# A change to a kernel

A Trainium2 kernel in raw Bass. Each change is traced through the code before it is run; then its result is given, and at the end why.

## The inputs

From the reference program:

~~~python
kernel_name = 'mk_prb_d1_jaxref_r8_0dc7c0'
_drawn_inputs = setup_inputs
def setup_inputs(seed: int=0):
    np.random.seed(seed)
    _w = jnp.asarray
    def _L0_attn_setup():
        import jax, jax.numpy as jnp
        import numpy as np
        HEADS = 16
        DIM_HEAD = 64
        RMS_EPS = 1e-12
        key = jax.random.key(seed)
        k1, k2, k3 = jax.random.split(key, 3)
        b, n, dim = (2, 256, 128)
        dim_inner = HEADS * DIM_HEAD
        x = jax.random.normal(k1, (b, n, dim), dtype=jnp.float32)
        gamma = jnp.ones((dim,), dtype=jnp.float32)
        w_qkv = jax.random.normal(k2, (dim, 3 * dim_inner), dtype=jnp.float32) * dim ** (-0.5)
        w_out = jax.random.normal(k3, (dim_inner, dim), dtype=jnp.float32) * dim_inner ** (-0.5)
        return {'x': x, 'gamma': gamma, 'w_qkv': w_qkv, 'w_out': w_out}
    _L0_attn_in = _L0_attn_setup()
    def _L0_ffn_setup():
        import jax, jax.numpy as jnp
        import numpy as np
        B, S, D, F, E = (2, 256, 128, 512, 8)
        LN_EPS = 1e-05
        def _layer_norm(x, gamma, beta):
            mu = jnp.mean(x, axis=-1, keepdims=True)
            var = jnp.mean(jnp.square(x - mu), axis=-1, keepdims=True)
            return (x - mu) * jax.lax.rsqrt(var + LN_EPS) * gamma + beta
        key = jax.random.key(seed)
        ks = jax.random.split(key, 8)
        def xavier(k, shape):
            fan_in, fan_out = (shape[-1], shape[-2])
            a = jnp.sqrt(6.0 / (fan_in + fan_out))
            return jax.random.uniform(k, shape, jnp.float32, -a, a)
        return {'tgt': jax.random.normal(ks[0], (B, S, D), jnp.float32), 'Wr': xavier(ks[1], (E, D)), 'br': jnp.zeros((E,), jnp.float32), 'W1': xavier(ks[2], (E, F, D)), 'b1': jnp.zeros((E, F), jnp.float32), 'W2': xavier(ks[3], (E, D, F)), 'b2': jnp.zeros((E, D), jnp.float32), 'gamma': jnp.ones((D,), jnp.float32), 'beta': jnp.zeros((D,), jnp.float32)}
    _L0_ffn_in = _L0_ffn_setup()
    _d = {'L0_attn_x': _L0_attn_in['x'], 'L0_attn_gamma': _L0_attn_in['gamma'], 'L0_attn_w_qkv': _L0_attn_in['w_qkv'], 'L0_attn_w_out': _L0_attn_in['w_out'], 'L0_ffn_Wr': _L0_ffn_in['Wr'], 'L0_ffn_br': _L0_ffn_in['br'], 'L0_ffn_W1': _L0_ffn_in['W1'], 'L0_ffn_b1': _L0_ffn_in['b1'], 'L0_ffn_W2': _L0_ffn_in['W2'], 'L0_ffn_b2': _L0_ffn_in['b2'], 'L0_ffn_gamma': _L0_ffn_in['gamma'], 'L0_ffn_beta': _L0_ffn_in['beta']}
    _x0 = _d['L0_attn_x']
    _d['L0_attn_x'] = jax.random.normal(jax.random.fold_in(jax.random.key(seed), 1), (4, 1024, 128), dtype=_x0.dtype)
    del _x0
    return _d
def setup_inputs(seed=0):
    import zlib
    import numpy as np
    out = dict(_drawn_inputs(seed))
    spreads = {'L0_attn_gamma': (1.0, 0.2),
     'L0_ffn_br': (0.0, 0.1),
     'L0_ffn_b1': (0.0, 0.1),
     'L0_ffn_b2': (0.0, 0.1),
     'L0_ffn_gamma': (1.0, 0.2),
     'L0_ffn_beta': (0.0, 0.1)}
    factors = {}
    for name, (base, spread) in spreads.items():
        noise = np.random.default_rng([zlib.crc32(name.encode()), seed]).standard_normal(out[name].shape)
        drawn = base * np.exp(spread * noise) if base else spread * noise
        out[name] = jnp.asarray(drawn.astype(out[name].dtype))
    for name, factor in factors.items():
        out[name] = (out[name] * factor).astype(out[name].dtype)
    return out
~~~

## The kernel

This version passes the check below. Parts that the changes do not touch are left out, as marked.

~~~python
from contextlib import ExitStack
import concourse.bass as bass
from concourse import mybir
ALU = mybir.AluOpType
ACT = mybir.ActivationFunctionType
AX_X = mybir.AxisListType.X
F32 = mybir.dt.float32
F32R = mybir.dt.float32r
BF16 = mybir.dt.bfloat16
I32 = mybir.dt.int32
U32 = mybir.dt.uint32
P = 128
BANK = 512
LN_EPS = 1e-5
RMS_EPS = 1e-12
TINY = 1e-30
MASKED = -1e30
def attention_and_experts(nc, x, attn_gamma, w_qkv, w_out, w_router, b_router,
                          w1, b1, w2, b2, ffn_gamma, ffn_beta, out):
    BATCH, SEQ, D = x.shape
    EXPERTS, FF, _ = w1.shape
    HEAD = 64
    HEADS = w_out.shape[0] // HEAD
    PAIRS = HEADS // 2
    TILES = SEQ // P
    ALL_TILES = BATCH * TILES
    HALVES = SEQ // BANK
    GROUP = BANK // P
    GROUPS = ALL_TILES // GROUP
    FT = FF // P
    SCALE = float(HEAD) ** -0.5
# ... lines 32 to 34 left out
    with ExitStack() as whole:
        def sb(ctx, name, shape, dt=F32):
            return ctx.enter_context(nc.sbuf_tensor(name, shape, dt))
        def ps(ctx, name, shape, dt=F32):
            return ctx.enter_context(nc.psum_tensor(name, shape, dt))
        def sem(name):
            return whole.enter_context(nc.semaphore(name))
# ... lines 42 to 50 left out
        REGIONS = 2
        RT = ALL_TILES // REGIONS
        REGION = 2 * RT + EXPERTS - 1
        SORTED = REGIONS * REGION
        sorted_x = nc.dram_tensor("sorted_x", [SORTED * P, D], F32).ap()
        sorted_y = nc.dram_tensor("sorted_y", [SORTED * P, D], F32).ap()
# ... lines 57 to 87 left out
        def rsqrt_guess(dve, v, y, t):
            yield dve.tensor_scalar(t.bitcast(I32), v.bitcast(I32), 1, None, ALU.logical_shift_right)
            yield dve.tensor_scalar(y.bitcast(I32), t.bitcast(I32), -1.0, float(0x5F3759DF), ALU.mult, ALU.add)
        def newton(dve, v, y, t):
            yield dve.tensor_tensor(t, y, y, ALU.mult)
            yield dve.scalar_tensor_tensor(out=t, in0=t, scalar=-0.5, in1=v, op0=ALU.mult, op1=ALU.mult)
            yield dve.scalar_tensor_tensor(out=y, in0=t, scalar=1.5, in1=y, op0=ALU.add, op1=ALU.mult)
        with ExitStack() as ph1:
            LOAD = 3
            RESULTS = 3
# ... lines 98 to 115 left out
            before = sb(ph1, "before", [P, EXPERTS, EXPERTS])
# ... lines 117 to 140 left out
            base = sb(ph1, "base", [P, EXPERTS])
            ends = sb(ph1, "ends", [P, EXPERTS])
            small = sb(ph1, "small", [P, EXPERTS, EXPERTS])
            slot = sb(ph1, "slot", [P, RT, EXPERTS])
# ... lines 145 to 182 left out
            def tbank_counts(n):
                return tbank[:, n * P:(n + 1) * P].rearrange("p (t e) -> p t e", e=EXPERTS)
            def freed(u):
                return u // 4 + 1
            UNROLL = 2 * LOAD
            FIRST = 3
            LOOPS = (SORTED - FIRST - 1) // UNROLL
            def expert_steps(eng, step):
                for j in range(FIRST):
                    step(j, j, None)
                with eng.Fori(0, LOOPS) as i:
                    for k in range(UNROLL):
                        step(i * UNROLL + (FIRST + k), FIRST + k, i)
                for j in range(FIRST + LOOPS * UNROLL, SORTED + 3):
                    step(j, j, None)
            def has(j, i, tile):
                return i is not None or 0 <= j + tile < SORTED
            def expert_of(eng, tile):
                return eng.value_load(tile_expert[0:1, bass.ds(tile, 1)], min_val=0, max_val=EXPERTS - 1)
            def times(k, i, ring):
                n = k // ring
                return n if i is None else i * (UNROLL // ring) + n
            with nc.Block() as block:
                @block.sync
                def _(sp):
                    for b in range(BATCH):
                        sp.dma_start(acc[:, b * TILES:(b + 1) * TILES],
                                     x_tiles[:, b * TILES:(b + 1) * TILES]).then_inc(x_loaded[b], 16)
                    sp.wait_ge(set_up, 1)
                    flat = sorted_x.rearrange("(p a) d -> p (a d)", p=P)
                    width = SORTED * P // 13
                    for i in range(13):
                        sp.dma_start(flat[:, i * width:(i + 1) * width], zeros[:]).then_inc(zeroed, 16)
                    src = sorted_x.rearrange("(j p) d -> p j d", p=P)
                    def load(m, slot):
                        sp.wait_ge(rows_turned, m * LOAD + 1)
                        sp.dma_start(rows[:, slot], src[:, bass.ds(m * LOAD, LOAD)]).then_inc(rows_loaded[slot], 16)
                    sp.wait_ge(turned, units.index(("w2", 1)) + 1)
                    loads = REGION // LOAD
                    for r in range(REGIONS):
                        sp.wait_ge(scattered[r], 16 * 2 * RT)
                        m = r * loads
                        if m % 2:
                            load(m, 1)
                            m += 1
                        rounds = ((r + 1) * loads - m) // 2
                        with sp.Fori(0, rounds) as i:
                            for slot in range(2):
                                load(i * 2 + (m + slot), slot)
                        if m + 2 * rounds < (r + 1) * loads:
                            load(m + 2 * rounds, 0)
                @block.gpsimd
                def _(pool):
                    pool.memset(zeros[:], 0.0).then_inc(set_up, 1)
                    pool.memset(ident[:], 1.0)
                    pool.memset(ones[:], 1.0)
                    pool.memset(earlier[:], 1.0)
                    pool.memset(restart[:], 1.0)
                    pool.iota(tile_no_int[:], [[1, REGION]], base=0, channel_multiplier=0)
                    pool.memset(before[:], 1.0).then_inc(set_up, 1)
                    pool.wait_ge(set_up, 2)
                    pool.memset(restart[:, :, 0:1], 0.0)
                    pool.affine_select(out=ident[:], in_=ident[:], pattern=[[1, P]], compare_op=ALU.is_equal,
                                       fill=0.0, base=0, channel_multiplier=-1).then_inc(set_up, 1)
                    pool.affine_select(out=earlier[:], in_=earlier[:], pattern=[[1, P]], compare_op=ALU.is_gt,
                                       fill=0.0, base=0, channel_multiplier=-1).then_inc(set_up, 1)
                    pool.affine_select(out=before[:], in_=before[:], pattern=[[1, EXPERTS], [-1, EXPERTS]],
                                       compare_op=ALU.is_gt, fill=0.0, base=0,
                                       channel_multiplier=0).then_inc(set_up, 1)
                    pool.tensor_copy(tile_no[:], tile_no_int[:]).then_inc(set_up, 1)
                    pool.wait_ge(zeroed, 16 * 13)
                    for r in range(REGIONS):
                        pool.wait_ge(slots_ready, r + 1)
                        for t in range(r * RT, (r + 1) * RT):
                            for n in range(2):
                                pool.indirect_dma_start(
                                    sorted_x, bass.IndirectOffsetOnAxis(ap=slots[:, n, t:t + 1], axis=0),
                                    xn[:, t], None).then_inc(scattered[r], 16)
                @block.scalar
                def _(act):
# ... lines 263 to 269 left out
                    for i in range(2):
                        act.dma_start(w1_raw[:, i * half:(i + 1) * half],
                                      w1_src[:, i * half:(i + 1) * half]).then_inc(w1_loaded[i], 16)
                    act.dma_start(w2_raw[:], w2.rearrange("e d f -> d e f")).then_inc(w2_loaded, 16)
                    act.dma_start(b2_all[:], b2.partition_broadcast(P)).then_inc(small_loaded, 16)
                    def normed(b):
                        act.wait_ge(xn_ready, b + 1)
                        if b >= 2:
                            act.wait_ge(turned, units.index(("n", (b - 1) * per_batch - 1)) + 1)
                        for t in range(TILES):
                            ins = act.activation(nrm[:, b % 2, t], xn[:, b * TILES + t], ACT.Copy,
                                                 scale=nscale[:, b * TILES + t:b * TILES + t + 1])
                        ins.then_inc(nrm_ready, 1)
# ... lines 283 to 304 left out
                    def exponentials(r):
                        act.wait_ge(exp_asked, r + 1)
                        act.activation(two[:, 1], gap[:], ACT.Exp).then_inc(exp_done, 1)
# ... lines 308 to 339 left out
                    def rows_to_hi(j, k):
                        act.wait_ge(rows_turned, j + 1 + (LOAD + 1))
                        act.activation(rowsT_hi[:, k % 2], turned_rows[k % 2], ACT.Copy).then_inc(rows_hi, 1)
# ... lines 343 to 348 left out
                def _(dve):
                    steps = [0]
                    def then(ins):
                        steps[0] += 1
                        ins.then_inc(dve_step, 1)
                        dve.wait_ge(dve_step, steps[0])
# ... lines 355 to 385 left out
                    def lower(u):
# ... lines 387 to 391 left out
                        if kind == "w1":
                            dve.tensor_tensor(w1T_lo[:, n], src[:], w1T_hi[:, n].bitcast(F32),
                                              ALU.subtract).then_inc(bank_free[u % 4], 1)
                        else:
                            cols = slice(n * BANK, (n + 1) * BANK)
                            dve.scalar_tensor_tensor(out=nT_lo[:, cols], in0=src[:], scalar=agamma[:, 0:1],
                                                     in1=nT_hi[:, cols].bitcast(F32), op0=ALU.mult,
                                                     op1=ALU.subtract).then_inc(bank_free[u % 4], 1)
                    def router(r):
                        over = [P, RT, EXPERTS]
# ... lines 402 to 418 left out
                        then(dve.tensor_reduce(two[:], prod[:], AX_X, ALU.add))
                        dve.tensor_tensor(gap[:], two[:, 1], two[:, 0], ALU.subtract).then_inc(exp_asked, 1)
                    def places(r):
                        toks = slice(r * RT, (r + 1) * RT)
# ... lines 423 to 476 left out
                    def rows_to_lo(j, k):
                        dve.wait_ge(rows_hi, j + 1)
                        dve.tensor_tensor(rowsT_lo[:, k % 2], turned_rows[k % 2], rowsT_hi[:, k % 2].bitcast(F32),
                                          ALU.subtract).then_inc(rows_split, 1)
                    def step(j, k, i):
                        if has(j, i, -2):
# ... lines 483 to 498 left out
                def _(pe):
                    def turn(u):
# ... lines 501 to 520 left out
                        else:
                            b = n // per_batch
                            pe.wait_ge(xn_ready if kind == "xn" else nrm_ready, b + 1)
                            for q in range(GROUP):
                                t = n * GROUP + q
# ... lines 526 to 528 left out
                    def logits(g):
                        u = units.index(("xn", g))
                        pe.wait_ge(bank_free[u % 4], freed(u))
                        if g == RT // GROUP:
                            pe.wait_ge(chosen_ready, 1)
                        for q in range(GROUP):
                            ins = pe.matmul(lbank[:, (g * GROUP + q) % RT], xnT[:, g % 2, q * P:(q + 1) * P], wrT[:],
                                            start=True, stop=True)
                        ins.then_inc(logits_done, 1)
                    def count(r):
                        pe.wait_ge(chosen_ready, r + 1)
                        pe.matmul(tbank_counts(0), earlier[:], chosen[:], start=True, stop=True)
                        pe.matmul(tbank_counts(1), ones[:], chosen[:], start=True, stop=True).then_inc(counted, 1)
# ... lines 542 to 568 left out
                    def turn_rows(j, k, i):
                        slot = k // LOAD % 2
                        if k % LOAD == 0:
                            pe.wait_ge(rows_loaded[slot], times(k, i, 2 * LOAD) * 16 + 16)
                        pe.transpose(turned_rows[k % 2], rows[:, slot, k % LOAD], ident[:]).then_inc(rows_turned, 1)
                    def step(j, k, i):
                        if has(j, i, 0):
# ... lines 576 to 607 left out
        qkv_loaded = sem("qkv_loaded")
        wout_loaded = sem("wout_loaded")
        wqk_hi_done = sem("wqk_hi_done")
        wqk_split = sem("wqk_split")
        mask_zeroed = sem("mask_zeroed")
        attn_consts = sem("attn_consts")
        max_scores = sem("max_scores")
        max_taken = sem("max_taken")
        max_split = sem("max_split")
        max_step = sem("max_step")
        misc_ready = sem("misc_ready")
        hi_done = sem("hi_done")
        lo_done = sem("lo_done")
        v_hi_done = sem("v_hi_done")
        v_done = sem("v_done")
        full_split = sem("full_split")
        diag_split = sem("diag_split")
        copies_done = sem("copies_done")
        shift_done = sem("shift_done")
        scores_ready = sem("scores_ready")
        probs_ready = sem("probs_ready")
        diag_masked = sem("diag_masked")
        pv_done = sem("pv_done")
        heads_out = [sem(f"heads_out{i}") for i in range(2)]
        recip_done = sem("recip_done")
        y_added = sem("y_added")
        stored = sem("stored")
        small2_loaded = sem("small2_loaded")
        group_taken = sem("group_taken")
        gathered = sem("gathered")
        x_again = sem("x_again")
        comb_step = sem("comb_step")
        with ExitStack() as ph2:
# ... lines 641 to 646 left out
            RING = 4
            probs = sb(ph2, "probs", [P, RING, BANK])
            p_hi = sb(ph2, "p_hi", [P, RING, BANK], F32R)
            p_lo = sb(ph2, "p_lo", [P, RING, BANK], F32R)
            heads = sb(ph2, "heads", [HEAD + 1, 2, SEQ])
            w_raw = sb(ph2, "w_raw", [P, 3, P])
# ... lines 653 to 663 left out
            two_y = sb(ph2, "two_y", [P, 2 * GROUP, D])
            x_row = sb(ph2, "x_row", [P, GROUP, D])
            gstat = sb(ph2, "gstat", [P, GROUP, 6])
            gmom = sb(ph2, "gmom", [P, GROUP, 2])
            gvar = sb(ph2, "gvar", [P, 3, GROUP])
            gsc = sb(ph2, "gsc", [P, 4, GROUP])
            max_ps = ps(ph2, "max_ps", [P, 2, BANK])
            score_ps = [ps(ph2, f"score_ps{i}", [P, BANK]) for i in range(2)]
            head_ps = ps(ph2, "head_ps", [P, SEQ])
            misc_ps = [ps(ph2, f"misc_ps{i}", [P, BANK]) for i in range(2)]
            chunks = [(half, j, max(half * BANK, j * P))
                      for half, keys in ((0, (0, 3, 1, 2)), (1, (0, 7, 1, 6, 2, 5, 4, 3))) for j in keys]
            LAST = [3, 11]
            CH = len(chunks)
            DIAG = [q0 == j * P for _, j, q0 in chunks]
            LAG = 3
            G = BATCH * 2
            max_parts = [(t, k0) for t in range(TILES) for k0 in range(0, (t + 1) * P, BANK)]
            MAX_AT = list(range(CH))
            assert len(max_parts) == CH and CH % 2 == 0
            PROJECT_AT = [{0: 0, 1: 1, 3: 2, 5: 3}, {1: 4, 5: 5}]
            GATHER_AT = [(1, c) for c in (6, 7, 8, 9, 10, 11)] + [(2, c) for c in (1, 3, 5)]
            COMBINE_AT = [(3, c) for c in (0, 3, 6, 8)] + [(4, c) for c in (0, 3, 6, 8)] + [(5, c) for c in (0, 3, 6)]
            COMBINE_STEPS = 22
            Y_AT = [4, 7, 9]
            y_units = [(0, 3), (3, 3), (6, 2)]
            CUT = 10
            def beside(g, c, last):
                order, at = [], g * CH + c
                final = G if last else 2 * G
                if g < final:
                    order.append(("score", g, c))
                if at >= LAG - 1 and (at - LAG + 1) // CH < final:
                    order.append(("low", (at - LAG + 1) // CH, (at - LAG + 1) % CH))
                if g + 1 < final and c in MAX_AT:
                    order.append(("max", g + 1, MAX_AT.index(c)))
                if c in PROJECT_AT[g % 2] and (g // 2 + 1) * 2 < final:
                    order.append(("project", g // 2 + 1, PROJECT_AT[g % 2][c]))
                if g and g < final and c in Y_AT:
                    order.append(("y", g - 1, Y_AT.index(c)))
                if g + 1 < final and c == 8:
                    order.append(("shift", g + 1, 0))
                if g < final and c == 2:
                    order.append(("shift", g, 1))
                if (g, c) in GATHER_AT:
                    order.append(("gather", GATHER_AT.index((g, c)), 0))
                if (g, c) in COMBINE_AT:
                    order.append(("combine", COMBINE_AT.index((g, c)), 0))
                if g == G - 3 and c == 10 and not last:
                    order.append(("weights", 0, 0))
                if at >= LAG:
                    order.append(("pv", (at - LAG) // CH, (at - LAG) % CH))
                return order
            def numbered(order, n):
                out_ = []
                for o in order:
                    misc = o[0] in ("project", "shift", "y")
                    out_.append((*o, n if misc else None))
                    n += misc
                return out_
            def misc_units(order):
                return [o[:3] for o in order if o[-1] is not None]
            before_loop = ([("project", 0, n) for n in range(6)] + [("max", 0, m) for m in range(len(max_parts))]
                           + [("shift", 0, 0)])
# ... lines 728 to 730 left out
            first_units = misc_units(before_loop)
            MISC0 = len(first_units)
            def plan(last):
                order = []
                for at in range(CUT, G * CH + (LAG if last else CUT)):
                    order += beside(at // CH, at % CH, last)
                if last:
                    order += [("y", G - 1, n) for n in range(len(y_units))]
                return numbered(order, MISC0)
            MISC = len(misc_units(plan(False)))
            assert MISC % 2 == 0
            def n_max(hp, g, m):
                return hp * (G * len(max_parts)) + (g * len(max_parts) + m)
            def n_chunk(hp, g, c):
                return hp * (G * CH) + (g * CH + c)
            def n_diag(hp, g, c):
                return hp * (G * sum(DIAG)) + (g * sum(DIAG) + sum(DIAG[:c]))
            def n_full(hp, g, c):
                return hp * (G * (CH - sum(DIAG))) + (g * (CH - sum(DIAG)) + c - sum(DIAG[:c]))
            def n_misc(hp, u):
                return hp * MISC + u
            def n_half(hp, g, half):
                return hp * (G * 2) + (g * 2 + half)
            def n_y(hp, g, n):
                return hp * (G * len(y_units)) + (g * len(y_units) + n)
            def n_batch(hp, p):
                return hp * BATCH + p
            def run(walk, eng):
                walk(0, before_loop, False)
                with eng.Fori(0, PAIRS - 1) as hp:
                    walk(hp, plan(False), False)
                walk(PAIRS - 1, plan(True), True)
            with nc.Block() as block:
                @block.sync
                def _(sp):
                    def weights(hp):
                        src = w_qkv.rearrange("d (s h c) -> d s h c", s=3, c=P)
                        sp.dma_start(w_raw[:], src[:, :, bass.ds(hp, 1)].rearrange("d s h c -> d (s h) c")
                                     ).then_inc(qkv_loaded, 16)
                    def out_weights(hp):
                        src = w_out.rearrange("(h s c) d -> c h s d", s=2, c=HEAD)
                        sp.dma_start(wo[0:HEAD, :, 0:D], src[:, bass.ds(hp, 1)].rearrange("c h s d -> c (h s) d")
                                     ).then_inc(wout_loaded, 16)
                    def copies(hp, p):
                        i = p % 2
                        sp.wait_ge(hi_done, n_batch(hp, p) * 8 + 8)
                        for s in range(2):
                            k_hi, q_hi = k_a[i][s][0:HEAD, :].bitcast(F32), q_a[i][s][0:HEAD, :].bitcast(F32)
                            sp.dma_start(k_a[i][s][HEAD:P, :].bitcast(F32), k_hi).then_inc(copies_done, 16)
                            sp.dma_start(q_b[i][s][0:HEAD, :].bitcast(F32), q_hi).then_inc(copies_done, 16)
                    weights(0)
                    sp.dma_start(fgamma[:], ffn_gamma.partition_broadcast(P)).then_inc(small2_loaded, 16)
                    sp.dma_start(fbeta[:], ffn_beta.partition_broadcast(P)).then_inc(small2_loaded, 16)
                    sp.wait_ge(attn_consts, 2)
                    out_weights(0)
                    def walk(hp, order, last):
                        for o in order:
                            if o[0] == "project" and o[2] == 3:
                                copies(hp, o[1])
                            if o[0] == "gather" and o[1] == 0:
                                sp.wait_ge(group_taken, hp + 1)
                                sp.dma_start(x_row[:], x_tiles[:, bass.ds(hp * GROUP, GROUP)]).then_inc(x_again, 16)
                            if o[0] == "project" and o[1] == BATCH - 1 and o[2] == 5 and not last:
                                sp.wait_ge(misc_ready, n_misc(hp, o[3]) + 1)
                                weights(hp + 1)
                            if o[0] == "y" and o[1:3] == (G - 1, len(y_units) - 1) and not last:
                                sp.wait_ge(misc_ready, n_misc(hp, o[3]) + 1)
                                out_weights(hp + 1)
                        if last:
                            sp.wait_ge(comb_step, PAIRS * COMBINE_STEPS)
                            for p in range(BATCH):
                                sp.wait_ge(y_added, n_y(hp, 2 * p + 1, len(y_units) - 1) + 2)
                                sp.dma_start(out_tiles[:, p * TILES:(p + 1) * TILES],
                                             acc[:, p * TILES:(p + 1) * TILES]).then_inc(stored, 16)
                            sp.wait_ge(stored, 16 * BATCH)
                    run(walk, sp)
                @block.gpsimd
                def _(pool):
                    pool.memset(wo[:], 0.0).then_inc(mask_zeroed, 1)
                    pool.memset(mask[:], 0.0).then_inc(mask_zeroed, 1)
                    for i in range(2):
                        pool.memset(v_hi[i][:, :, :, HEAD:HEAD + 1].bitcast(F32), 1.0).then_inc(mask_zeroed, 1)
                    pool.wait_ge(mask_zeroed, 4)
                    tri = mask[:, SEQ - P:SEQ]
                    pool.affine_select(out=tri, in_=tri, pattern=[[-1, P]], compare_op=ALU.is_ge, fill=MASKED,
                                       base=0, channel_multiplier=1).then_inc(attn_consts, 1)
                    pool.wait_ge(attn_consts, 1)
                    pool.memset(wo[HEAD:HEAD + 1, :, D:D + 1], 1.0).then_inc(attn_consts, 1)
                    n = 2
                    for i in range(2):
                        for s in range(2):
                            pool.wait_ge(attn_consts, n)
                            pool.memset(k_b[i][s][HEAD:HEAD + 2, :].bitcast(F32), 1.0).then_inc(attn_consts, 1)
                            n += 1
                    pool.wait_ge(attn_consts, n)
                    def walk(hp, order, last):
                        for o in order:
                            if o[0] == "gather" and o[1]:
                                n = o[1] - 1
                                pool.wait_ge(group_taken, hp + 1)
                                pool.sem_inc(waited, 1)
                                pool.indirect_dma_start(
                                    two_y[:, n], None, sorted_y,
                                    bass.IndirectOffsetOnAxis(ap=places[:, n:n + 1], axis=0)).then_inc(gathered, 16)
                            if o[0] != "score":
                                continue
                            _, g, c, _ = o
                            slot = (g * CH + c) % RING
                            pool.wait_ge(probs_ready, n_chunk(hp, g, c) + 1 + 2)
                            if DIAG[c]:
                                pool.sem_inc(waited, 1)
                                for tile in (probs[:, slot, 0:P], p_hi[:, slot, 0:P].bitcast(F32)):
                                    out_tile = p_hi[:, slot, 0:P] if tile.tensor.name == "p_hi" else tile
                                    ins = pool.affine_select(out=out_tile, in_=tile, pattern=[[1, P]],
                                                             compare_op=ALU.is_ge, fill=0.0, base=0,
                                                             channel_multiplier=-1)
                                ins.then_inc(diag_masked, 1)
                            else:
                                pool.tensor_tensor(p_lo[:, slot], probs[:, slot], p_hi[:, slot].bitcast(F32),
                                                   ALU.subtract).then_inc(full_split, 1)
                    run(walk, pool)
                @block.scalar
                def _(act):
                    act.sem_inc(probs_ready, 2)
                    act.sem_inc(heads_out[0], 1)
                    act.sem_inc(heads_out[1], 1)
                    def w_hi(hp):
                        act.wait_ge(qkv_loaded, hp * 16 + 16)
                        act.activation(wqk_hi[:], w_raw[:, 0:2], ACT.Copy).then_inc(wqk_hi_done, 1)
                    def project(hp, p, n, u):
                        i = p % 2
                        act.wait_ge(misc_ready, n_misc(hp, u) + 1)
                        src = misc_ps[u % 2]
                        if n < 4:
                            dst, cols = (q_a, k_a)[n // 2][i], slice(n % 2 * BANK, (n % 2 + 1) * BANK)
                            for s in range(2):
                                act.activation(dst[s][0:HEAD, cols], src[s * HEAD:(s + 1) * HEAD, :],
                                               ACT.Copy).then_inc(hi_done, 1)
                        else:
                            t = (n - 4) * GROUP
                            act.activation(v_hi[i][:, t:t + GROUP, :, 0:HEAD],
                                           src[:].rearrange("p (t s c) -> p t s c", s=2, c=HEAD),
                                           ACT.Copy).then_inc(v_hi_done, 1)
                    def shifts(hp, g, half, u):
                        act.wait_ge(misc_ready, n_misc(hp, u) + 1)
                        dst = q_b[g // 2 % 2][g % 2]
                        act.activation(dst[HEAD:HEAD + 2, half * BANK:(half + 1) * BANK], misc_ps[u % 2][0:2, :],
                                       ACT.Copy).then_inc(shift_done, 1)
                    w_hi(0)
                    def walk(hp, order, last):
                        for o in order:
                            kind, g, c, u = o
                            if kind == "score":
                                half, j, q0 = chunks[c]
                                width = (half + 1) * BANK - q0
                                act.wait_ge(scores_ready, n_chunk(hp, g, c) + 1)
                                act.wait_ge(pv_done, n_chunk(hp, g, c) + 1)
                                for p in (probs, p_hi):
                                    ins = act.activation(p[:, (g * CH + c) % RING, 0:width],
                                                         score_ps[(g * CH + c) % 2][:, 0:width], ACT.Exp,
                                                         scale=SCALE)
                                ins.then_inc(probs_ready, 1)
                            elif kind == "project":
                                project(hp, g, c, u)
                            elif kind == "weights":
                                w_hi(hp + 1)
                            elif kind == "shift":
                                shifts(hp, g, c, u)
                            elif kind == "pv" and c in LAST:
                                half = LAST.index(c)
                                cols = slice(half * BANK, (half + 1) * BANK)
                                act.wait_ge(pv_done, n_chunk(hp, g, c) + 1 + RING)
                                act.activation(heads[:, g % 2, cols], head_ps[0:HEAD + 1, cols],
                                               ACT.Copy).then_inc(heads_out[half], 1)
                    run(walk, act)
                @block.vector
                def _(dve):
                    def w_lo(hp):
                        dve.wait_ge(wqk_hi_done, hp + 1)
                        dve.tensor_tensor(wqk_lo[:], w_raw[:, 0:2], wqk_hi[:].bitcast(F32),
                                          ALU.subtract).then_inc(wqk_split, 1)
                    def project(hp, p, n, u):
                        i = p % 2
                        if n >= 4:
                            t = (n - 4) * GROUP
                            dve.wait_ge(v_hi_done, n_batch(hp, p) * 2 + (n - 3))
                            dve.tensor_tensor(v_lo[i][:, t:t + GROUP],
                                              misc_ps[u % 2][:].rearrange("p (t s c) -> p t s c", s=2, c=HEAD),
                                              v_hi[i][:, t:t + GROUP, :, 0:HEAD].bitcast(F32),
                                              ALU.subtract).then_inc(v_done, 1)
                            return
                        cols = slice(n % 2 * BANK, (n % 2 + 1) * BANK)
# ... lines 923 to 929 left out
                    def maximum(hp, g, m):
# ... lines 931 to 941 left out
                        if (t, k0) in ((3, 0), (7, BANK)):
# ... lines 943 to 948 left out
                            dve.tensor_scalar(shift[:, g % 2, rows, 0], top, -1.0, None,
                                              ALU.mult).then_inc(max_step, 1)
                            dve.wait_ge(max_step, hp * (G * 3) + (g * 3 + 1 + 2 * half))
                            dve.scalar_tensor_tensor(out=shift[:, g % 2, rows, 1], in0=top,
                                                     scalar=-1.0, in1=shift[:, g % 2, rows, 0].bitcast(F32),
                                                     op0=ALU.mult, op1=ALU.subtract).then_inc(max_split, 1)
                    steps = [0]
                    def then(hp, ins):
                        steps[0] += 1
                        ins.then_inc(comb_step, 1)
                        dve.wait_ge(comb_step, hp * COMBINE_STEPS + steps[0])
                        dve.sem_inc(waited, 1)
                    def combine(hp, part):
                        toks, over = bass.ds(hp * GROUP, GROUP), [P, GROUP, D]
                        if part == 0:
                            steps[0] = 0
                            dve.wait_ge(x_again, hp * 16 + 16)
                            dve.tensor_copy(gsc[:, 0], mean[:, toks])
                            dve.tensor_copy(gsc[:, 1], rstd[:, toks])
                            then(hp, dve.tensor_copy(gsc[:, 2:4], weights[:, :, toks]))
                            for q in range(GROUP):
                                ins = dve.tensor_scalar(x_row[:, q], x_row[:, q], gsc[:, 0, q:q + 1],
                                                        gsc[:, 1, q:q + 1], ALU.subtract, ALU.mult)
                            then(hp, ins)
                        elif part in (1, 2):
                            if part == 1:
                                dve.wait_ge(gathered, hp * (16 * 2 * GROUP) + 16 * 2 * GROUP)
                            for q in range(GROUP):
                                ins = dve.scalar_tensor_tensor(out=x_row[:, q], in0=two_y[:, (part - 1) * GROUP + q],
                                                               scalar=gsc[:, 1 + part, q:q + 1], in1=x_row[:, q],
                                                               op0=ALU.mult, op1=ALU.add)
                            then(hp, ins)
                        elif part == 3:
                            for q in range(GROUP):
                                ins = dve.bn_stats(gstat[:, q], x_row[:, q])
                            then(hp, ins)
                            for q in range(GROUP):
                                ins = dve.bn_aggr(gmom[:, q], gstat[:, q])
                            then(hp, ins)
                            then(hp, dve.tensor_scalar(gvar[:, 0], gmom[:, :, 1], LN_EPS, None, ALU.add))
                        elif part == 4:
                            for ins in rsqrt_guess(dve, gvar[:, 0], gvar[:, 1], gvar[:, 2]):
                                then(hp, ins)
                        elif part in (5, 6, 7):
                            for ins in newton(dve, gvar[:, 0], gvar[:, 1], gvar[:, 2]):
                                then(hp, ins)
                        elif part == 8:
                            for q in range(GROUP):
                                ins = dve.tensor_scalar(x_row[:, q], x_row[:, q], gmom[:, q, 0:1],
                                                        gvar[:, 1, q:q + 1], ALU.subtract, ALU.mult)
                            then(hp, ins)
                        elif part == 9:
                            then(hp, dve.tensor_tensor(x_row[:], x_row[:], fgamma[:].unsqueeze(1).broadcast_to(over),
                                                       ALU.mult))
                        elif part == 10:
                            then(hp, dve.tensor_tensor(x_row[:], x_row[:], fbeta[:].unsqueeze(1).broadcast_to(over),
                                                       ALU.add))
                            group = acc[:, toks]
                            then(hp, dve.tensor_tensor(group, group, x_row[:], ALU.add))
                            assert steps[0] == COMBINE_STEPS
                    def add_y(hp, g, n, u):
                        t0, tiles = y_units[n]
                        src = misc_ps[u % 2][:, 0:tiles * (D + 1)].rearrange("p (t d) -> p t d", t=tiles)
                        dve.wait_ge(misc_ready, n_misc(hp, u) + 1)
                        dve.reciprocal(rden[:, u % 2, 0:tiles], src[:, :, D]).then_inc(recip_done, 1)
                        dve.wait_ge(recip_done, n_y(hp, g, n) + 1)
                        for t in range(tiles):
                            row = acc[:, g // 2 * TILES + t0 + t]
                            ins = dve.scalar_tensor_tensor(out=row, in0=src[:, t, 0:D], scalar=rden[:, u % 2, t:t + 1],
                                                           in1=row, op0=ALU.mult, op1=ALU.add)
                        ins.then_inc(y_added, 1)
# ... lines 1020 to 1024 left out
                    def walk(hp, order, last):
                        for o in order:
                            kind, g, c, u = o
                            if kind == "max":
                                maximum(hp, g, c)
                            elif kind == "project":
                                project(hp, g, c, u)
                            elif kind == "weights":
                                w_lo(hp + 1)
                            elif kind == "y":
                                add_y(hp, g, c, u)
                            elif kind == "gather" and g == 0:
                                dve.tensor_copy(places[:].rearrange("p (n q) -> p n q", n=2),
                                                slots[:, :, bass.ds(hp * GROUP, GROUP)]).then_inc(group_taken, 1)
                            elif kind == "combine":
                                combine(hp, g)
                            elif kind == "low" and DIAG[c]:
                                half, j, q0 = chunks[c]
                                slot, width = (g * CH + c) % RING, (half + 1) * BANK - q0
                                dve.wait_ge(diag_masked, n_diag(hp, g, c) + 1)
                                dve.tensor_tensor(p_lo[:, slot, 0:width], probs[:, slot, 0:width],
                                                  p_hi[:, slot, 0:width].bitcast(F32),
                                                  ALU.subtract).then_inc(diag_split, 1)
                    run(walk, dve)
                @block.tensor
                def _(pe):
                    def misc_read(hp, kind, g, n):
                        if kind == "project" and n < 4:
                            pe.wait_ge(lo_done, n_batch(hp, g) * 4 + (n + 1))
                        elif kind == "project":
                            pe.wait_ge(v_done, n_batch(hp, g) * 2 + (n - 3))
                        elif kind == "shift":
                            pe.wait_ge(shift_done, n_half(hp, g, n) + 1)
                        else:
                            pe.wait_ge(y_added, n_y(hp, g, n) + 2)
                    def misc_bank(hp, u):
                        if u >= 2:
                            misc_read(hp, *units[u - 2])
                        if 0 <= u - MISC0 < 2:
                            kind, g, n = misc_units(plan(False))[u - MISC0 - 2]
                            misc_read(hp, kind, g - (BATCH if kind == "project" else G), n)
                        return misc_ps[u % 2]
                    def project(hp, p, n, u):
                        toks = (p % BATCH) * SEQ
                        dst = misc_bank(hp, u)
                        if n < 4:
# ... lines 1071 to 1076 left out
                            ins = pe.matmul(dst[:], wqk_lo[:, w], nT_hi[:, cols], start=False, stop=True)
                        else:
                            for q in range(GROUP):
                                t0 = toks + ((n - 4) * GROUP + q) * P
# ... lines 1081 to 1083 left out
                    def max_scores_of(hp, g, m):
                        i, s = g // 2 % 2, g % 2
                        t, k0 = max_parts[m]
                        k1 = min((t + 1) * P, k0 + BANK)
                        if m == 0 and s == 0:
                            pe.wait_ge(copies_done, n_batch(hp, g // 2) * 64 + 64)
                            pe.wait_ge(lo_done, n_batch(hp, g // 2) * 4 + 4)
                        if g or m >= 2:
                            pe.wait_ge(max_taken, n_max(hp, g, m) - 1)
                        pe.matmul(max_ps[:, m % 2, 0:k1 - k0], q_a[i][s][:, t * P:(t + 1) * P],
                                  k_a[i][s][:, k0:k1], start=True, stop=True).then_inc(max_scores, 1)
                    def shifts(hp, g, half, u):
                        dst = misc_bank(hp, u)
                        pe.wait_ge(max_split, n_half(hp, g, half) + 1)
                        for q in range(GROUP):
                            ins = pe.transpose(dst[0:2, q * P:(q + 1) * P],
                                               shift[:, g % 2, half * GROUP + q, :].bitcast(F32), ident[:])
                        ins.then_inc(misc_ready, 1)
                    def score(hp, g, c):
                        half, j, q0 = chunks[c]
                        i, s = g // 2 % 2, g % 2
                        dst = score_ps[(g * CH + c) % 2][:, 0:(half + 1) * BANK - q0]
                        keys, qs = slice(j * P, (j + 1) * P), slice(q0, (half + 1) * BANK)
                        pe.wait_ge(probs_ready, n_chunk(hp, g, c) + 1)
                        if j == 0:
                            pe.wait_ge(shift_done, n_half(hp, g, half) + 1)
                        pe.matmul(dst, k_a[i][s][:, keys], q_a[i][s][:, qs], start=True, stop=False)
                        pe.matmul(dst, k_b[i][s][:, keys], q_b[i][s][:, qs], start=False,
                                  stop=True).then_inc(scores_ready, 1)
                    def values(hp, g, c):
                        half, j, q0 = chunks[c]
                        i, s = g // 2 % 2, g % 2
                        width = (half + 1) * BANK - q0
                        if DIAG[c]:
                            pe.wait_ge(diag_split, n_diag(hp, g, c) + 1)
                        else:
                            pe.wait_ge(full_split, n_full(hp, g, c) + 1)
                        if j == 0:
                            pe.wait_ge(heads_out[half], hp * G + (g + 1))
                        if c == 0:
                            pe.wait_ge(v_done, n_batch(hp, g // 2) * 2 + 2)
                        slot, cols = (g * CH + c) % RING, slice(q0, (half + 1) * BANK)
                        pe.matmul(head_ps[0:HEAD + 1, cols], v_hi[i][:, j, s], p_hi[:, slot, 0:width],
                                  start=(j == 0), stop=False)
                        pe.matmul(head_ps[0:HEAD, cols], v_lo[i][:, j, s], p_hi[:, slot, 0:width],
                                  start=False, stop=False)
                        pe.matmul(head_ps[0:HEAD + 1, cols], v_hi[i][:, j, s], p_lo[:, slot, 0:width],
                                  start=False, stop=c in LAST).then_inc(pv_done, 1)
                    def project_out(hp, g, n, u):
                        t0, tiles = y_units[n]
                        dst = misc_bank(hp, u)
                        if n == 0:
# ... lines 1136 to 1139 left out
                        for t in range(tiles):
                            q0 = (t0 + t) * P
                            ins = pe.matmul(dst[:, t * (D + 1):(t + 1) * (D + 1)], heads[:, g % 2, q0:q0 + P],
                                            wo[:, g % 2], start=True, stop=True)
                        ins.then_inc(misc_ready, 1)
                    units = []
                    pe.wait_ge(attn_consts, 6)
                    def walk(hp, order, last):
                        units[:] = first_units + ([] if order is before_loop else misc_units(order))
                        for kind, g, c, u in order:
                            if kind == "score":
# ... lines 1151 to 1162 left out
_INS = ['L0_attn_x', 'L0_attn_gamma', 'L0_attn_w_qkv', 'L0_attn_w_out', 'L0_ffn_Wr', 'L0_ffn_br', 'L0_ffn_W1',
        'L0_ffn_b1', 'L0_ffn_W2', 'L0_ffn_b2', 'L0_ffn_gamma', 'L0_ffn_beta']
_OUTS = [((4, 1024, 128), 'float32')]
def kernel(**inputs):
# ... lines 1167 to 1172 left out
    for name in _INS:
        a = _np.ascontiguousarray(inputs[name])
        arrays[f"in_{name}_dram"] = a
        args.append(nc.dram_tensor(f"in_{name}_dram", a.shape, _mybir.dt.from_np(a.dtype), kind="ExternalInput").ap())
    for i, (shape, dtype) in enumerate(_OUTS):
        dt = _mybir.dt.from_np(_np.dtype(dtype))
        args.append(nc.dram_tensor(f"out_{i}_dram", shape, dt, kind="ExternalOutput").ap())
# ... lines 1180 to 1184 left out
~~~

## The check

Each version is built for the chip and then run in the instruction-level simulator with its race detector on. The run must end, and the outputs must be finite and agree with the reference within bounds. A version can fail by a data race, a semaphore race, a deadlock, NaN or inf, wrong values, a read of memory that it has not written, or a refusal by the build. The simulator fills memory that was never written with NaN and refuses most reads of bytes that still belong to an earlier tile.

## Change 1, to the kernel above

~~~diff
--- before.py
+++ after.py
@@ -620,8 +620,8 @@
         lo_done = sem("lo_done")
         v_hi_done = sem("v_hi_done")
         v_done = sem("v_done")
-        full_split = sem("full_split")
-        diag_split = sem("diag_split")
+        pool_split = sem("pool_split")
+        dve_split = sem("dve_split")
         copies_done = sem("copies_done")
         shift_done = sem("shift_done")
         scores_ready = sem("scores_ready")
@@ -676,6 +676,8 @@
             LAST = [3, 11]
             CH = len(chunks)
             DIAG = [q0 == j * P for _, j, q0 in chunks]
+            WIDTH = [(half + 1) * BANK - q0 for half, _, q0 in chunks]
+            BY_DVE = [DIAG[c] and WIDTH[c] > 2 * P for c in range(CH)]
             LAG = 3
             G = BATCH * 2
             max_parts = [(t, k0) for t in range(TILES) for k0 in range(0, (t + 1) * P, BANK)]
@@ -743,10 +745,10 @@
                 return hp * (G * len(max_parts)) + (g * len(max_parts) + m)
             def n_chunk(hp, g, c):
                 return hp * (G * CH) + (g * CH + c)
-            def n_diag(hp, g, c):
-                return hp * (G * sum(DIAG)) + (g * sum(DIAG) + sum(DIAG[:c]))
-            def n_full(hp, g, c):
-                return hp * (G * (CH - sum(DIAG))) + (g * (CH - sum(DIAG)) + c - sum(DIAG[:c]))
+            def n_dve(hp, g, c):
+                return hp * (G * sum(BY_DVE)) + (g * sum(BY_DVE) + sum(BY_DVE[:c]))
+            def n_pool(hp, g, c):
+                return hp * (G * (CH - sum(BY_DVE))) + (g * (CH - sum(BY_DVE)) + c - sum(BY_DVE[:c]))
             def n_misc(hp, u):
                 return hp * MISC + u
             def n_half(hp, g, half):
@@ -844,10 +846,13 @@
                                     ins = pool.affine_select(out=out_tile, in_=tile, pattern=[[1, P]],
                                                              compare_op=ALU.is_ge, fill=0.0, base=0,
                                                              channel_multiplier=-1)
-                                ins.then_inc(diag_masked, 1)
-                            else:
-                                pool.tensor_tensor(p_lo[:, slot], probs[:, slot], p_hi[:, slot].bitcast(F32),
-                                                   ALU.subtract).then_inc(full_split, 1)
+                                if BY_DVE[c]:
+                                    ins.then_inc(diag_masked, 1)
+                            if not BY_DVE[c]:
+                                w = WIDTH[c]
+                                pool.tensor_tensor(p_lo[:, slot, 0:w], probs[:, slot, 0:w],
+                                                   p_hi[:, slot, 0:w].bitcast(F32),
+                                                   ALU.subtract).then_inc(pool_split, 1)
                     run(walk, pool)
                 @block.scalar
                 def _(act):
@@ -1038,13 +1043,13 @@
                                                 slots[:, :, bass.ds(hp * GROUP, GROUP)]).then_inc(group_taken, 1)
                             elif kind == "combine":
                                 combine(hp, g)
-                            elif kind == "low" and DIAG[c]:
+                            elif kind == "low" and BY_DVE[c]:
                                 half, j, q0 = chunks[c]
                                 slot, width = (g * CH + c) % RING, (half + 1) * BANK - q0
-                                dve.wait_ge(diag_masked, n_diag(hp, g, c) + 1)
+                                dve.wait_ge(diag_masked, n_dve(hp, g, c) + 1)
                                 dve.tensor_tensor(p_lo[:, slot, 0:width], probs[:, slot, 0:width],
                                                   p_hi[:, slot, 0:width].bitcast(F32),
-                                                  ALU.subtract).then_inc(diag_split, 1)
+                                                  ALU.subtract).then_inc(dve_split, 1)
                     run(walk, dve)
                 @block.tensor
                 def _(pe):
@@ -1114,10 +1119,10 @@
                         half, j, q0 = chunks[c]
                         i, s = g // 2 % 2, g % 2
                         width = (half + 1) * BANK - q0
-                        if DIAG[c]:
-                            pe.wait_ge(diag_split, n_diag(hp, g, c) + 1)
+                        if BY_DVE[c]:
+                            pe.wait_ge(dve_split, n_dve(hp, g, c) + 1)
                         else:
-                            pe.wait_ge(full_split, n_full(hp, g, c) + 1)
+                            pe.wait_ge(pool_split, n_pool(hp, g, c) + 1)
                         if j == 0:
                             pe.wait_ge(heads_out[half], hp * G + (g + 1))
                         if c == 0:
~~~

### Trace

1. The diff, hunk by hunk.
   - Semaphores `full_split` and `diag_split` become `pool_split` and `dve_split`; the count is unchanged.
   - Lists `WIDTH` and `BY_DVE` are added.
   - `n_diag` and `n_full` become `n_dve` and `n_pool`, counted over `BY_DVE`.
   - Pool walk: `diag_masked` is incremented only where `BY_DVE[c]`. Where `not BY_DVE[c]`, Pool writes `p_lo[:, slot, 0:w]` from `probs` and `p_hi` and increments `pool_split`.
   - Vector walk: "low" runs only for `BY_DVE[c]`, waits on `n_dve`, and increments `dve_split`.
   - PE `values`: waits on `dve_split` or `pool_split` by `BY_DVE[c]`.

2. The tables by hand. `chunks` holds 12 entries.
   - Half 0, keys 0,3,1,2: q0 = 0,384,128,256, widths 512,128,384,256, all diagonal.
   - Half 1, keys 0,7,1,6,2,5,4,3: q0 = 512,896,512,768,512,640,512,512 and widths 512,128,512,256,512,384,512,512. The diagonal ones are keys 7,6,5,4, at c = 5,7,9,10.
   - `WIDTH > 256` and diagonal gives `BY_DVE` true at c = 0,2,9,10, so 4 per head.
   - Pool takes c = 1,3,5,7 (diagonal, widths 128,256,128,256) and c = 4,6,8,11 (full, width 512), so 8 per head.

3. Do the semaphore counts agree?
   - `n_dve(0,0,c)+1` for c = 0,2,9,10 gives 1,2,3,4. The next head's c = 0 gives 5.
   - `n_pool` at c = 1,3,4,5,6,7,8,11 gives `sum` differences 0..7, so waits 1..8. The next head's c = 1 is 8 + 1 - 1 + 1 = 9.
   - With G = 8, pair hp = 3 begins at 3*64 = 192 for `pool_split` and 3*32 = 96 for `dve_split`.
   - The last chunk, hp = 7, g = 7, c = 11, is 448 + 56 + 7 + 1 = 512 increments. Pool issues one per such chunk in the same order.
   - `diag_masked` is incremented exactly on the four chunks whose "low" waits for it. The counts close.

4. Can a wait be starved?
   - Pool at chunk c waits on `probs_ready >= n_chunk + 3`, where the Scalar engine starts it at 2, so chunk c's two exponentials are done.
   - Pool needs nothing new from the Vector engine. Its gather waits on `group_taken`, which the Vector engine issues at (1,6).
   - Vector "low" lies two chunks behind. The only Pool results it needs before that copy are from earlier chunks, and Pool reaches those before its gather at (1,7).
   - PE takes `pv` three chunks behind. `max`, `shift` and `project` are unchanged. No cycle appears.

5. Is the ring reuse ordered?
   - Chunk at = 5 (slot 1) overwrites `probs`, `p_hi` and `p_lo` of at = 1.
   - The Scalar engine has `act.wait_ge(pv_done, n_chunk(hp, g, c) + 1)`. The pv path waits for `n_chunk + 1 + RING` after chunk c, which implies an initial offset of 4. So at = 5 waits for 6, which is chunk 1 done.
   - PE's chunk 1 waited on `pool_split`, so Pool's reads of `probs` and `p_hi` had finished too.
   - Pool's new write to `p_lo` comes after `probs_ready`, hence after PE's old read. A slot last written by the Vector engine (at = 9, slot 1, then at = 13, which is head 1's c = 1) is ordered by `dve_split`, PE's `pv_done` and the Scalar engine. That place holds.

6. Are the extents and operands legal?
   - c = 1 has w = 128: the exponentials wrote `0:width` = 0:128, the subtraction reads 0:128, and PE reads `p_lo[:, slot, 0:128]`.
   - c = 3 has w = 256: the select touches 0:128, and columns 128:256 come from the exponential. Nothing unwritten is read.
   - Full chunks still have w = 512.
   - All operands are in SBUF with equal shapes and partitions, and `p_hi` is read as F32 by the same bitcast as before.
   - The list names are bound before the helper functions and walks that use them. SBUF does not grow.

7. What now stands next to what on Pool? For c = 1 the queue holds, in order:
   - the wait on `probs_ready` and `pool.sem_inc(waited, 1)`
   - `affine_select` on `probs[:, 1, 0:128]`
   - `affine_select` on `p_hi[:, 1, 0:128]`, with no increment, because `if BY_DVE[c]` is false
   - `tensor_tensor(p_lo[:, 1, 0:128], probs..., p_hi...)`

   The last one reads exactly the 128 columns the two selects write. No semaphore is raised by either select and none is waited on before the subtraction. Before the change the reader was the Vector engine, behind `dve.wait_ge(diag_masked, ...)`. For these four chunks that wait is gone with nothing in its place.

8. Does Pool's queue order close this? The Trainium skill, on the GPSIMD engine, says consecutive Pool instructions are not a barrier: completion gates whatever waits on the semaphore and does not hold the next instruction back. The stale read it documents is across cores. Here writer and reader cover the same partitions, so each core reads what it wrote itself, and that measured case does not directly apply. It also says a write is complete only once drained into SBUF, which is later than when the core pushed it. Program order therefore gives no stated completion before the read.

9. How does the printed code treat such pairs on Pool?
   - `pool.memset(ident[:], 1.0)` and the in-place `affine_select` on `ident` have `pool.wait_ge(set_up, 2)` between them.
   - The `iota` into `tile_no_int` and its `tensor_copy` stand on either side of that same wait.
   - `mask` has `pool.wait_ge(mask_zeroed, 4)` between its memset and its select.
   - The Vector engine's `then` waits on its own increment after each dependent step.

   Every printed same-engine write-then-read pair through SBUF carries a semaphore. The new pair is the only one without.

10. Is the PE side affected? PE reads masked `p_hi` after `pool_split`, which is raised by the subtraction. In the earlier code the `probs` select was likewise covered only by the increment of the later `p_hi` select, so a later Pool completion was accepted as covering earlier ones. That covers a consumer beyond the semaphore. It does not make the subtraction's own read wait.

11. Would the values differ? If the simulator executes Pool effects in order, `p_lo` is 0 - 0 in the masked part and right elsewhere. The numbers would then agree, so the exposure is to the race detector.

12. Lines partly left out (`step`, `maximum`, PE's `walk`) could name the old helpers; that cannot be judged and is set aside.

13. Weighing. Counts, ring reuse, extents and progress all hold. The one fault is the unordered read of `probs` and `p_hi` after the in-place selects on Pool, present at the first c = 1 and at every narrow diagonal chunk. The doubt is that same-partition Pool order may be accepted as enough. The forecast is a data race reported on that pair.

Verdict before the run: it fails with a data race (chance of passing: 33 in 100).

### Result

The version failed with a data race.

~~~text
RaceCondition: Single-core race (core 0)
READ(probs) without proper synchronization with prior op WRITE(probs) which is Pool instruction #94, but this READ is only synchronized with Pool instructions through #91.
Prior Instruction I-3061 :  PL TensorScalarAffineSelect out=[dt.float32@probs_set+512:[[2048, 128], [1, 128]]] in=[R[Pool_zero], dt.float32@probs_set+512:[[2048, 128], [1, 128]]] base=0 pattern=[[1, 128]] channel_multiplier=-1 compare_op=AluOpType.is_ge fill_value=nan 
Current Instruction I-3063 :  PL TensorTensor out=[dt.float32r@p_lo_set+512:[[2048, 128], [1, 128]]] in=[dt.float32@probs_set+512:[[2048, 128], [1, 128]], dt.float32@p_hi_set+512:[[2048, 128], [1, 128]]] op=AluOpType.subtract  update:S[pool_split]++1
~~~

## Trying a fix

Step 7 found it: `TensorTensor` I-3063 reads slot 1 of `probs` (`probs_set+512`), while select I-3061, Pool #94, is unwaited; synchronization reaches only #91. Pool must wait for its own selects. `diag_masked`, again raised at every diagonal chunk and counted by `n_diag`, supplies that without another semaphore.

~~~diff
--- before.py
+++ after.py
@@ -750,4 +750,6 @@
             def n_pool(hp, g, c):
                 return hp * (G * (CH - sum(BY_DVE))) + (g * (CH - sum(BY_DVE)) + c - sum(BY_DVE[:c]))
+            def n_diag(hp, g, c):
+                return hp * (G * sum(DIAG)) + (g * sum(DIAG) + sum(DIAG[:c]))
             def n_misc(hp, u):
                 return hp * MISC + u
@@ -847,7 +849,8 @@
                                                              compare_op=ALU.is_ge, fill=0.0, base=0,
                                                              channel_multiplier=-1)
-                                if BY_DVE[c]:
-                                    ins.then_inc(diag_masked, 1)
+                                ins.then_inc(diag_masked, 1)
                             if not BY_DVE[c]:
+                                if DIAG[c]:
+                                    pool.wait_ge(diag_masked, n_diag(hp, g, c) + 1)
                                 w = WIDTH[c]
                                 pool.tensor_tensor(p_lo[:, slot, 0:w], probs[:, slot, 0:w],
@@ -1047,5 +1050,5 @@
                                 half, j, q0 = chunks[c]
                                 slot, width = (g * CH + c) % RING, (half + 1) * BANK - q0
-                                dve.wait_ge(diag_masked, n_dve(hp, g, c) + 1)
+                                dve.wait_ge(diag_masked, n_diag(hp, g, c) + 1)
                                 dve.tensor_tensor(p_lo[:, slot, 0:width], probs[:, slot, 0:width],
                                                   p_hi[:, slot, 0:width].bitcast(F32),
~~~

The increment on the `p_hi` select, last of the pair, now precedes the subtraction through a wait. Each head raises `diag_masked` eight times; c = 1 waits for 2, and Vector at c = 9 waits for 7. Both consumers use `n_diag`, so counts also close across pairs. Pool waits only for issued work, so no deadlock is expected. The remaining risks are that one increment may not cover the `probs` select, or that another fault was hidden; the earlier Vector wait makes the first unlikely. Chance of passing: 88 in 100.

The patched version passed the check.

The run confirms that Pool's wait on `diag_masked` orders the subtraction after both selects; the patched version was not run on a chip. It cures the fault that the checker reported and keeps the new split of chunks. Pool gives up running on from the selects into the subtraction at the four narrow diagonal chunks. The recount for the Vector engine was not tested alone. No other printed place needs the wait.

## Why change 1 failed

The deciding rule comes from the message: program order on Pool does not order a read after a write, so the reader needs an explicit drain or a wait that covers the write, such as a wait on the writer's increment or, as here for the `probs` select, on that of a later Pool compute instruction. Harm on a chip is not settled: the Trainium skill's GPSIMD page documents stale reads across cores, while here writer and reader share cores.

The trace in hindsight. The forecast was right. Step 7 decided it, and steps 8 and 9 supported it. The recount of step 3 holds: 4 Vector and 8 Pool chunks per head, with `pool_split` ending at 512.

Step 5 took the initial `pv_done` offset of 4 from another wait, because the line that sets it is left out. Step 11 was a guess about values; the patched version's right values do not test it.

The failing run settles the doubt of step 13 for the checker: same-partition Pool order is not accepted. It also settles step 12's doubt about old helper names, since the version was built and simulated. The pass of the patched version bears out step 10: the increment of the later select covers the earlier one.

To carry over. When a change moves a consumer onto the engine that produces its input, check that some wait or explicit drain still covers the producer's completion once the cross-engine wait is gone, such as a wait on the increment of the producer or of a later compute instruction on its engine. Recount every remaining wait on that semaphore.
